# A change to a kernel

A Trainium2 kernel in raw Bass. Each change is traced through the code before it is run; then its result is given, and at the end why.

## The inputs

From the reference program:

~~~python
kernel_name = 'mk_adj_preln_d2_adj_256_422be1'
~~~

The reference program's inputs, by name, type and shape:

~~~text
x: float32 [64, 256, 256]
adj: float32 [64, 256, 256]
L0_gnn_W: float32 [256, 256]
L0_gnn_b: float32 [256]
L1_gnn_w_se: float32 [3, 256]
L1_gnn_b_se: float32 [3]
L1_gnn_conv1_w: float32 [256, 256, 1]
L1_gnn_bn1_g: float32 [256]
L1_gnn_bn1_b: float32 [256]
L1_gnn_bn1_m: float32 [256]
L1_gnn_bn1_v: float32 [256]
L1_gnn_conv2_w: float32 [256, 256, 17]
L1_gnn_bn2_g: float32 [256]
L1_gnn_bn2_b: float32 [256]
L1_gnn_bn2_m: float32 [256]
L1_gnn_bn2_v: float32 [256]
L1_gnn_w_msg: float32 [256, 256]
L1_gnn_b_msg: float32 [256]
L1_gnn_w_ih: float32 [768, 512]
L1_gnn_b_ih: float32 [768]
L1_gnn_w_hh: float32 [768, 256]
L1_gnn_b_hh: float32 [768]
~~~

## The kernel

This version passes the check below. Parts that the changes do not touch are left out, as marked.

~~~python
import math
from contextlib import ExitStack
import numpy as np
import concourse.bass as bass
from concourse import mybir
F32 = mybir.dt.float32
F32R = mybir.dt.float32r
ACT = mybir.ActivationFunctionType
ALU = mybir.AluOpType
AX_X = mybir.AxisListType.X
NT = 80
NF = NT // 2
TILE = 64
EPS = 1e-5
TINY = 1e-30
def bins():
    return [(0, False), (NF, False)] + [(f, im) for f in range(1, NF) for im in (False, True)]
def dft_table():
    t = np.arange(128)[:, None]
    out = []
    for shift in (72, 8, -56, -120):
        s = t + shift
        inside = (s >= 0) & (s < NT)
        for f, im in bins():
            v = -np.sin(2 * np.pi * f * s / NT) if im else np.cos(2 * np.pi * f * s / NT)
            out.append(np.where(inside, v, 0.0))
    return np.ascontiguousarray(np.concatenate(out, axis=1).astype(np.float32))
def idft_table():
    g = np.zeros((4 * NT, 256))
    s = np.arange(TILE) + 8
    for j in range(4):
        for r, (f, im) in enumerate(bins()):
            v = -np.sin(2 * np.pi * f * s / NT) if im else np.cos(2 * np.pi * f * s / NT)
            g[j * NT + r, j * TILE:j * TILE + TILE] = v * ((1.0 if f in (0, NF) else 2.0) / NT)
    last = np.zeros((128, 64))
    last[:64] = g[256:320, 192:256]
    return np.ascontiguousarray(np.concatenate([g[:128, :128], g[128:256, 64:256], last], axis=1).astype(np.float32))
def tap_table():
    k = np.arange(17) - 8
    out = np.zeros((7, 17, 4, 20, 7))
    for r, (f, im) in enumerate(bins()):
        v = np.sin(2 * np.pi * k * f / NT) if im else np.cos(2 * np.pi * k * f / NT)
        for o in range(7):
            out[o, :, r // 20, r % 20, o] = v
    of = np.repeat(np.eye(7), 17, axis=0)
    return np.ascontiguousarray(np.concatenate([out.reshape(119, 560), of], axis=1).astype(np.float32))
class Place:
    def __init__(self, nc, at):
        self.nc, self.at = nc, at
    def __call__(self, name, shape, dt=F32):
        t = self.nc.alloc_sbuf_tensor_at(name, shape, dt, offset=self.at)
        self.at += -(-4 * math.prod(shape[1:]) // 32) * 32
        return t
    def hl(self, name, shape):
        return [self(f"{name}{h}", shape, F32R) for h in "hl"]
class Engine:
    def __init__(self, e):
        self.e, self.past = e, {}
    def wait_ge(self, sem, v):
        if v > self.past.get(sem.name, 0):
            self.past[sem.name] = v
            self.e.wait_ge(sem, v)
def mm3(lhs, rhs, o, first, last, pairs):
    n = 3 * len(pairs)
    i = 0
    for l, r in pairs:
        for a, c in ((0, 0), (0, 1), (1, 0)):
            yield lhs[a][l], rhs[c][r], o, first and i == 0, last and i == n - 1
            i += 1
def multiply(e, steps):
    for l, r, o, start, stop in steps:
        done = e.matmul(o, l, r, start=start, stop=stop, skip_group_check=True)
    return done
NAMES = """
half one ident_in col_in eye2_in w0_in b0_in tt_in w1_in se_in bm_in ft_in gt_in taps_in s2t
consts crs diag rows normrow w1s chi clo ones taps
ldx0 ldx1 ldx2 ldx3 lda st0 ag0a ag0 deg0 degm rs0 dd sd sbias hd hdhi hdlo ajt raw ah ajhi ajlo agg aghi aglo
out0 u x2 sx20 sx21 st1 ag1a ag1 rs1 n1b xn xnt xt sxt xxhi xxlo s uv cm0 cm1 tcm0 tcm1 h1 mshi mslo
dist af am axhi axlo nmp nm snm dft0 dft1 xe0 xe1 sxh0 sxh1
unit wev0 wev1 lxh0 lxh1 xhi xlo whi wlo wneg frq ye0 ye1 sy0 sy1 sy2 sy3
lwg0 lwg1 lwg2 lwg3 lwg4 lwg5 wghi wg ly0 ly1 ly2 lxn0 lxn1 lnm0 lnm1 nmhi nmlov nmlop xnhi xnlov xnlop
idf xct xchi xclo ghn gr gin gz gn tr v w nn tz dl e oo lx20 lx21 ot osb so0 so1
""".split()
def gnn_kernel(nc, x, adj, w0t, w1mt, wset, wgt, w2r, bc, cols, ftab, gtab, ttab, eye, out):
    NB = x.shape[0]
    NP, NG = NB // 2, NB // 4
    NW = -(-256 // 7)
    UNITS = 2 * -(-NW // 3)
    x_v = x.rearrange("b (t p) c -> b p t c", p=128)
    adj_v = adj.rearrange("b (t p) m -> b p t m", p=128)
    out_v = out.rearrange("b (t p) c -> b p t c", p=128)
    x2_d = nc.dram_tensor("x2_d", (NB, 128, 512), F32, kind="Internal").ap()
    xh_d = nc.dram_tensor("xh_d", (NG, 128, 2, NT * 16), F32, kind="Internal").ap()
    xn_d = nc.dram_tensor("xn_d", (NP, 128, 2, 2, 256), F32, kind="Internal").ap()
    y_d = nc.dram_tensor("y_d", (NB, 4 * NT, 256), F32, kind="Internal").ap()
    nm_d = nc.dram_tensor("nm_d", (NB, 128, 512), F32, kind="Internal").ap()
    with ExitStack() as ctx:
        S = {n: ctx.enter_context(nc.semaphore(n)) for n in NAMES}
        P = [ctx.enter_context(nc.psum_tensor(f"P{i}", [128, 512], F32)) for i in range(8)]
# ... lines 100 to 104 left out
        gt = keep("gt", [128, 384])
# ... lines 106 to 109 left out
        taps = keep("taps", [119, NW, 256])
# ... lines 111 to 117 left out
        yt = [third(f"yt{i}", [128, 3, 256]) for i in range(2)]
        p1, p2, p3 = Place(nc, keep.at), Place(nc, keep.at), Place(nc, keep.at)
        hdx = p1.hl("hdx", [128, 2, 256])
        ajh = [p1(f"ajh{i}", [128, 512], F32R) for i in range(2)]
        ajl = [p1(f"ajl{i}", [128, 512], F32R) for i in range(2)]
        hd = p1("hd", [128, 2, 256])
        ah = p1("ah", [128, 512])
        xs = [p1(f"x{i}", [128, 2, 256]) for i in range(4)]
        a_ = p1("a", [128, 2, 256])
        eye2 = p1("eye2", [128, 512])
        w0 = p1.hl("w0", [128, 2, 256])
        w1m = p1.hl("w1m", [128, 2, 512])
        wse = p1.hl("wse", [128, 2, 128])
        b0 = p1("b0", [128, 256])
        b1m = p1("b1m", [128, 512])
        half = p1("half", [128, 4])
        s2t = p1("s2t", [119, NW])
        sm = [p1(f"sm{i}", [128, 64]) for i in range(7)]
        at = [p1(f"at{i}", [128, 512]) for i in range(6)]
        ag = p1.hl("ag", [128, 512])
        x2 = [p1(f"x2{i}", [128, 2, 256]) for i in range(2)]
        xn = p1("xn", [128, 2, 256])
        xt = p1("xt", [128, 512])
        xx = p1.hl("xx", [128, 512])
        stage = Place(nc, p1.at)
        st_w0 = stage("st_w0", [128, 2, 256])
        st_w1 = stage("st_w1", [128, 2, 512])
        st_se = stage("st_se", [128, 2, 128])
        ones = stage("ones", [128, 128])
        diag = stage("diag", [128, 6, 128])
        s1r = stage("s1r", [128, 256])
        s2r = stage("s2r", [128, 7 * NW])
# ... lines 150 to 177 left out
        TURNS = NB + 8
        def loaded(b, ring):
            return 16 * (b // ring + 1)
        def parts(b):
            return min(7, 256 - 7 * b)
        def live(i, lag, n=NB):
            return 0 <= i - lag < n
        def first_sync(e, i):
            if live(i, 8):
                b = i - 8
                e.wait_ge(S["nm"], b + 1)
                e.e.dma_start(nm_d[b], nm[:, :]).then_inc(S["snm"], 16)
            if live(i, 0):
                e.wait_ge(S["x2"], i - 3)
                e.e.dma_start(xs[i % 4][:, :, :], x_v[i]).then_inc(S[f"ldx{i % 4}"], 16)
                e.wait_ge(S["ajt"], i)
                e.wait_ge(S["deg0"], i)
                e.e.dma_start(a_[:, :, :], adj_v[i]).then_inc(S["lda"], 16)
            if live(i, 4):
                b = i - 4
                e.wait_ge(S["x2"], b + 1)
                e.e.dma_start(x2_d[b], x2[b % 2][:, :, :].rearrange("p t c -> p (t c)")).then_inc(S[f"sx2{b % 2}"], 16)
            if live(i, 5):
                b = i - 5
                e.wait_ge(S["xt"], b + 1)
                e.e.dma_start(xn_d[b // 2][:, :, b % 2, :],
                              xt[:, :].rearrange("p (c t) -> p c t", c=2)).then_inc(S["sxt"], 16)
            if live(i, 8) and i % 4 == 3:
                g = (i - 8) // 4
                e.wait_ge(S["xe0"], 4 * g + 4)
                e.wait_ge(S["xe1"], 4 * g + 4)
                e.e.dma_start(xh_d[g], xst[g % 2][:, :, :, :].rearrange("p c r t -> p c (r t)")).then_inc(
                    S[f"sxh{g % 2}"], 16)
        def spectrum_out(e, b, c):
            g, j = b // 4, b % 4
            src = P[(AJ, OUT0)[c]][:, 0:4 * NT].rearrange("p (j r) -> p r j", j=4)
            dst = xst[g % 2][:, c, :, 4 * j:4 * j + 4]
            e.wait_ge(S[f"dft{c}"], b + 1)
            e.wait_ge(S[f"sxh{g % 2}"], 16 * (g // 2))
            if c == 0:
                e.e.copy(dst, src).then_inc(S["xe0"], 1)
            else:
                e.e.tensor_copy(dst, src).then_inc(S["xe1"], 1)
        def first_scalar(e, i):
            if live(i, 2):
                b = i - 2
                e.wait_ge(S["hd"], b + 1)
                e.wait_ge(S["agg"], b)
                e.e.copy(hdx[0][:, :, :], hd[:, :, :]).then_inc(S["hdhi"], 1)
# ... lines 227 to 268 left out
            if live(i, 5):
                b = i - 5
                e.wait_ge(S["s"], b + 1)
                e.wait_ge(S["dist"], b)
                e.wait_ge(S["col_in"], 16)
                e.wait_ge(S["ones"], 1)
                e.e.activation(uv[0:32, :, :], P[SXN][0:32, 0:256].unsqueeze(1).broadcast_to((32, 2, 256)),
# ... lines 276 to 297 left out
                    t = e.e.activation(hd[:, n, :], xs[b % 4][:, n, :], ACT.Relu,
                                       bias=m[:, 34 + n:35 + n], scale=m[:, 32 + n:33 + n])
                t.then_inc(S["hd"], 1)
            if live(i, 6):
                b = i - 6
                e.wait_ge(S["tcm0"], b + 1)
                e.wait_ge(S["tcm1"], b + 1)
                e.wait_ge(S["dft1"], b - 1)
                e.e.activation(h1[b % 2][:, :, :], tcm[:, :, 0:256], ACT.Relu).then_inc(S["h1"], 1)
            if live(i, 4):
                b = i - 4
                e.wait_ge(S["xnt"], b + 1)
                e.wait_ge(S["sxt"], 16 * b)
                e.wait_ge(S["xxhi"], b)
                e.e.copy(xt[:, :], P[SXN][:, :]).then_inc(S["xt"], 1)
        def norm(e, m, base, aggregated, done, b):
            st = m[:, base:base + 12].rearrange("p (t s) -> p t s", t=2)
            mv = m[:, base + 12:base + 16].rearrange("p (t s) -> p t s", t=2)
            for i in range(2):
                t = e.e.bn_aggr(mv[:, i, :], st[:, i, :])
            t.then_inc(aggregated, 1)
            e.wait_ge(aggregated, b + 1)
            e.e.tensor_scalar(m[:, base + 16:base + 18], mv[:, :, 0], -1.0, None, ALU.mult)
            e.e.tensor_scalar(m[:, base + 18:base + 20], mv[:, :, 1], EPS, None, ALU.add).then_inc(done, 1)
        def first_vector(e, i):
            if live(i, 2):
                b = i - 2
                e.wait_ge(S["hdhi"], b + 1)
                e.wait_ge(S["agg"], b)
                e.e.tensor_tensor(hdx[1][:, :, :], hd[:, :, :], hdx[0][:, :, :], ALU.subtract).then_inc(S["hdlo"], 1)
            if live(i, 6):
                b = i - 6
                e.wait_ge(S["cm0"], b + 1)
                e.wait_ge(S["mslo"], b)
                e.wait_ge(S["h1"], b)
                e.wait_ge(S["normrow"], 2)
                e.wait_ge(S["bm_in"], 16)
                e.e.tensor_tensor(tcm[:, 0, :], P[CM0][:, :], b1m[:, :], ALU.add).then_inc(S["tcm0"], 1)
            if live(i, 5):
                b = i - 5
# ... lines 338 to 340 left out
                e.wait_ge(S["s"], b)
                e.e.tensor_tensor(xx[1][:, :], P[SXN][:, :], xx[0][:, :], ALU.subtract).then_inc(S["xxlo"], 1)
            if live(i, 1):
                b = i - 1
                e.wait_ge(S["raw"], b + 1)
                e.wait_ge(S["ajlo"], b)
                e.wait_ge(S["eye2_in"], 16)
                e.e.tensor_tensor(ah[:, :], P[AJ][:, :], eye2[:, :], ALU.add).then_inc(S["ah"], 1)
            if live(i, 0):
                b = i
                m = sm[b % 7]
                st = m[:, 0:12].rearrange("p (t s) -> p t s", t=2)
                e.wait_ge(S[f"ldx{b % 4}"], loaded(b, 4))
                e.wait_ge(S["hd"], b - 6)
                e.wait_ge(S["u"], b - 6)
# ... lines 356 to 359 left out
            if live(i, 3):
# ... lines 361 to 365 left out
                e.wait_ge(S["xn"], b - 1)
                e.wait_ge(S["b0_in"], 16)
                for n in range(2):
                    t = e.e.scalar_tensor_tensor(
# ... lines 370 to 372 left out
            if live(i, 0):
                b = i
                m = sm[b % 7]
                e.wait_ge(S["lda"], 16 * (b + 1))
                e.e.tensor_reduce(m[:, 22:24], a_[:, :, :], AX_X, ALU.add).then_inc(S["deg0"], 1)
                e.wait_ge(S["deg0"], b + 1)
                e.e.tensor_scalar(m[:, 24:26], m[:, 22:24], -1.0, None, ALU.is_gt)
                e.e.tensor_scalar(m[:, 20:22], m[:, 22:24], 1.0, TINY, ALU.add, ALU.max).then_inc(S["degm"], 1)
            if live(i, 3):
                b = i - 3
                o = x2[b % 2]
                e.wait_ge(S["u"], b + 1)
                e.wait_ge(S[f"ldx{b % 4}"], loaded(b, 4))
                e.e.scalar_tensor_tensor(out=o[:, :, :], in0=o[:, :, :], scalar=0.0, in1=xs[b % 4][:, :, :],
                                         op0=ALU.max, op1=ALU.add).then_inc(S["x2"], 1)
            if live(i, 6):
                b = i - 6
                e.wait_ge(S["mshi"], b + 1)
                e.wait_ge(S["nmp"], b)
                e.e.scalar_tensor_tensor(out=ms[1][:, :, :], in0=tcm[:, :, 256:512], scalar=0.0, in1=ms[0][:, :, :],
                                         op0=ALU.max, op1=ALU.subtract).then_inc(S["mslo"], 1)
            if live(i, 2):
                b = i - 2
                e.wait_ge(S["aghi"], b + 1)
                e.wait_ge(S["out0"], b)
                e.e.tensor_tensor(ag[1][:, :], P[AG][:, :], ag[0][:, :], ALU.subtract).then_inc(S["aglo"], 1)
            if live(i, 7):
                spectrum_out(e, i - 7, 1)
            if live(i, 3):
                b = i - 3
                st = sm[b % 7][:, 40:52].rearrange("p (t s) -> p t s", t=2)
                e.wait_ge(S["x2"], b + 1)
                for n in range(2):
                    t = e.e.bn_stats(st[:, n, :], x2[b % 2][:, n, :])
                t.then_inc(S["st1"], 1)
            if live(i, 0):
                e.wait_ge(S["st0"], i + 1)
                norm(e, sm[i % 7], 0, S["ag0a"], S["ag0"], i)
            if live(i, 3):
                b = i - 3
                e.wait_ge(S["st1"], b + 1)
                norm(e, sm[b % 7], 40, S["ag1a"], S["ag1"], b)
            if live(i, 5):
                b = i - 5
                e.wait_ge(S["cm1"], b + 1)
                e.wait_ge(S["mslo"], b)
                e.wait_ge(S["h1"], b)
                e.e.tensor_tensor(tcm[:, 1, :], P[CM1][:, :], b1m[:, :], ALU.add).then_inc(S["tcm1"], 1)
        def first_gpsimd(e, i):
            if live(i, 4):
                b = i - 4
                m = sm[b % 7]
                e.wait_ge(S["ag1"], b + 1)
                e.e.tensor_tensor(m[:, 36:38], m[:, 58:60], half[:, 0:2], ALU.pow).then_inc(S["rs1"], 1)
                e.wait_ge(S["rs1"], b + 1)
                e.e.tensor_tensor(m[:, 38:40], m[:, 56:58], m[:, 36:38], ALU.mult).then_inc(S["n1b"], 1)
            if live(i, 1):
                b = i - 1
                m = sm[b % 7]
                e.wait_ge(S["ag0"], b + 1)
                e.wait_ge(S["degm"], b + 1)
                e.e.tensor_tensor(m[:, 26:30], m[:, 18:22], half[:, 0:4], ALU.pow).then_inc(S["rs0"], 1)
                e.wait_ge(S["rs0"], b + 1)
                e.e.tensor_tensor(m[:, 30:32], m[:, 28:30], m[:, 24:26], ALU.mult).then_inc(S["dd"], 1)
                e.wait_ge(S["dd"], b + 1)
                e.e.tensor_tensor(m[:, 32:34], m[:, 26:28], m[:, 30:32], ALU.mult).then_inc(S["sd"], 1)
                e.wait_ge(S["sd"], b + 1)
                e.e.tensor_tensor(m[:, 34:36], m[:, 16:18], m[:, 32:34], ALU.mult).then_inc(S["sbias"], 1)
            if live(i, 6):
                b = i - 6
                e.wait_ge(S["af"], b + 1)
                e.wait_ge(S["raw"], b + 1)
                e.e.tensor_tensor(af[:, :], af[:, :], at[b % 6][:, :], ALU.mult).then_inc(S["am"], 1)
                e.wait_ge(S["axhi"], b + 1)
                e.wait_ge(S["nmp"], b)
                e.e.tensor_tensor(ax[1][:, :], af[:, :], ax[0][:, :], ALU.subtract).then_inc(S["axlo"], 1)
            if live(i, 1):
                b = i - 1
                e.wait_ge(S["ajhi"], b + 1)
                e.wait_ge(S["agg"], b - 1)
                e.e.tensor_tensor(ajl[b % 2][:, :], ah[:, :], ajh[b % 2][:, :], ALU.subtract).then_inc(S["ajlo"], 1)
            if live(i, 12, NW):
                j = i - 12
                e.wait_ge(S["taps_in"], 32)
                e.wait_ge(S["s2t"], 2)
                n = 17 * parts(j)
                e.e.tensor_scalar(taps[0:n, j, :], taps[0:n, j, :], s2t[0:n, j:j + 1], None,
                                  ALU.mult).then_inc(S["taps"], 1)
        def first_tensor(e, i):
            if live(i, 1):
                b = i - 1
                e.wait_ge(S["lda"], 16 * (b + 1))
                e.wait_ge(S["ident_in"], 16)
                e.wait_ge(S["ah"], b)
                e.wait_ge(S["xe0"], b - 6)
                for m in range(2):
                    for n in range(2):
                        t = e.e.transpose(P[AJ][:, m * 256 + n * 128:m * 256 + n * 128 + 128],
                                          a_[:, n, m * 128:m * 128 + 128], ident[:, :])
# ... lines 472 to 510 left out
            if live(i, 5):
# ... lines 512 to 515 left out
                multiply(e.e, mm3([{c: h[:, c, :] for c in range(2)} for h in wse],
                                  [{c: h[:, c * 256:c * 256 + 256] for c in range(2)} for h in xx],
                                  P[SXN][:, 0:256], True, True, [(0, 0), (1, 1)])).then_inc(S["s"], 1)
            if live(i, 7):
                b = i - 7
                e.wait_ge(S["h1"], b + 1)
                e.wait_ge(S["ft_in"], 16)
                for c, k, freed in ((0, AJ, "ah"), (1, OUT0, "u")):
                    e.wait_ge(S[freed], min(b + (7, 5)[c], NB))
# ... lines 525 to 531 left out
            if live(i, 5):
                b = i - 5
                for k, n, name, freed in ((CM1, 1, "cm1", "tcm1"), (CM0, 0, "cm0", "tcm0")):
                    e.wait_ge(S[freed], b)
                    multiply(e.e, mm3([{c: h[:, c * 256 + n * 128:c * 256 + n * 128 + 128] for c in range(2)}
                                       for h in xx],
                                      [{c: h[:, c, :] for c in range(2)} for h in w1m],
                                      P[k][:, :], True, True, [(0, 0), (1, 1)])).then_inc(S[name], 1)
            if live(i, 4):
                b = i - 4
# ... lines 542 to 557 left out
        def unit_parts(n):
            m = n % UNITS
            j = 3 * (m % (UNITS // 2))
            return m // (UNITS // 2), j, min(3, NW - j)
        def filter_unit(e, n):
            part = n // UNITS
            c, j0, turns = unit_parts(n)
            k = 4 + n % 4
            e.wait_ge(S["taps"], NW)
            e.wait_ge(S["tt_in"], 16)
            e.wait_ge(S[f"wev{n % 2}"], n // 2 - 1)
# ... lines 569 to 589 left out
                e.e.tensor_copy(dst, src).then_inc(S["wev1"], 1)
        def units_in(f, chunk):
            part, m = f // 10, 2 * (f % 10) + chunk
            if part == 3 or m >= 18:
                return range(0)
            return range(UNITS * (part + 1) + UNITS * m // 18, UNITS * (part + 1) + UNITS * (m + 1) // 18)
        def load_spectra(e, q):
            for n in range(2):
                e.wait_ge(S[f"sxh{n}"], 16 * (NG // 2))
            e.wait_ge(S["xhi"], 2 * q - 2)
            e.wait_ge(S["xlo"], 2 * q - 2)
            for c in range(2):
                e.e.dma_start(xl[q % 2][:, 16 * c:16 * c + 16, :],
                              xh_d[:, :, c, 64 * q:64 * q + 64].rearrange("g p r -> p g r")).then_inc(
                                  S[f"lxh{q % 2}"], 16)
        def bin_of(f, c):
            return xl[f // 2 % 2][:, 16 * c:16 * c + 16, 32 * (f % 2):32 * (f % 2) + 32].rearrange(
                "p g (q t) -> p q g t", q=2)
        def by_group(t, c):
            return t[:, c, :, :].rearrange("p q (g t) -> p q g t", g=16)
        def spectra_hi(e, f):
            e.wait_ge(S[f"lxh{f // 2 % 2}"], 2 * loaded(f // 2, 2))
            e.wait_ge(S["frq"], 2 * f - 2)
            for c in range(2):
                t = e.e.copy(by_group(xh[f % 2][0], c), bin_of(f, c))
            t.then_inc(S["xhi"], 1)
        def spectra_lo(e, f):
            e.wait_ge(S["xhi"], f + 1)
            e.wait_ge(S["frq"], 2 * f - 2)
            for c in range(2):
                t = e.e.tensor_tensor(by_group(xh[f % 2][1], c), bin_of(f, c), by_group(xh[f % 2][0], c), ALU.subtract)
            t.then_inc(S["xlo"], 1)
        def weights_of(f):
            return wf[f // 10 % 2][:, 2 * (f % 10):2 * (f % 10) + 2, :, :]
        def both(t):
            return t[:, :, 1:3, :].rearrange("p c q o -> p q c o")
        def weights_hi(e, f):
            for n in range(2):
                e.wait_ge(S[f"wev{n}"], UNITS // 2 * (f // 10 + 1))
            e.wait_ge(S["frq"], 2 * f - 2)
            e.e.copy(both(wh[f % 2][0]), weights_of(f)).then_inc(S["whi"], 1)
        def weights_lo(e, f):
            h, l = wh[f % 2]
            e.wait_ge(S["whi"], f + 1)
            e.wait_ge(S["frq"], 2 * f - 2)
            e.e.tensor_tensor(both(l), weights_of(f), both(h), ALU.subtract).then_inc(S["wlo"], 1)
            e.wait_ge(S["wlo"], f + 1)
            for t in (h, l):
                d = e.e.tensor_scalar(t[:, :, 0, :], t[:, :, 2, :], -1.0, None, ALU.mult)
            d.then_inc(S["wneg"], 1)
        def freq(e, f, chunk):
            n = 2 * f + chunk
            o = P[n % 4]
            e.wait_ge(S["xhi"], f + 1)
            e.wait_ge(S["xlo"], f + 1)
            e.wait_ge(S["whi"], f + 1)
            e.wait_ge(S["wneg"], f + 1)
            e.wait_ge(S[f"ye{chunk}"], f - 1)
            xb, wb = xh[f % 2], wh[f % 2]
            def x_(h, c, q):
                return xb[h][:, c, q, 128 * chunk:128 * chunk + 128]
# ... lines 651 to 656 left out
            else:
                for c in range(2):
                    for q in range(2):
                        t = multiply(e.e, mm3([{0: x_(h, c, q)} for h in range(2)],
                                              [{0: w[:, c, 1 - q:3 - q, :].rearrange("p q o -> p (q o)")} for w in wb],
                                              o[:, :], c == 0 and q == 0, c == 1 and q == 1, [(0, 0)]))
            t.then_inc(S["frq"], 1)
        def freq_out(e, f, chunk):
            n = 2 * f + chunk
            e.wait_ge(S["frq"], n + 1)
            e.wait_ge(S[f"sy{n % 4}"], 16 * (n // 4))
            if chunk == 0:
                e.e.copy(yo[n % 4][:, :], P[n % 4][:, :]).then_inc(S["ye0"], 1)
            else:
                e.e.tensor_copy(yo[n % 4][:, :], P[n % 4][:, :]).then_inc(S["ye1"], 1)
        def freq_store(e, f, chunk):
            n = 2 * f + chunk
            e.wait_ge(S[f"ye{chunk}"], f + 1)
            dst = y_d[32 * chunk:32 * chunk + 32].rearrange("b (j r) o -> (b j) r o", j=4)[:, 2 * f:2 * f + 2, :]
            e.e.dma_start(dst, yo[n % 4][:, :].rearrange("p (r o) -> p r o", r=2)).then_inc(S[f"sy{n % 4}"], 16)
        def load_wg(e, c):
            e.wait_ge(S["whi"], 30)
            e.wait_ge(S["wlo"], 30)
            e.e.dma_start(raw_wg[c][:, :], wgt.rearrange("(k p) n -> k p n", p=128)[c]).then_inc(S[f"lwg{c}"], 16)
        def load_y(e, b):
            e.wait_ge(S["idf"], b - 2)
            for n in (b // 32, b // 32 + 2):
                e.wait_ge(S[f"sy{n}"], 16 * (2 * NF // 4))
            e.e.dma_start(yt[b % 3][:, 0:2, :],
                          y_d[b][0:256].rearrange("(k p) o -> p k o", p=128)).then_inc(S[f"ly{b % 3}"], 16)
            e.e.dma_start(yt[b % 3][0:64, 2, :], y_d[b][256:320]).then_inc(S[f"ly{b % 3}"], 16)
        def load_pair(e, p):
            e.wait_ge(S["whi"], 30)
            e.wait_ge(S["wlo"], 30)
            e.wait_ge(S["dl"], 2 * (p - 1))
            e.e.dma_start(xnf[p % 2][:, :, :, :], xn_d[p]).then_inc(S[f"lxn{p % 2}"], 16)
        def load_nm(e, b):
            e.wait_ge(S["whi"], 30)
            e.wait_ge(S["wlo"], 30)
            e.wait_ge(S["nmlov"], min(b - 1, 2))
            e.wait_ge(S["nmlop"], b - 3)
            e.e.dma_start(nms[b % 2][:, :, :].rearrange("p c t -> p (c t)"), nm_d[b]).then_inc(S[f"lnm{b % 2}"], 16)
        def load_x2(e, b):
            e.wait_ge(S[f"so{b % 2}"], 16 * (b // 2))
            e.e.dma_start(x2l[b % 2][:, :], x2_d[b]).then_inc(S[f"lx2{b % 2}"], 16)
        def store_out(e, b):
            e.wait_ge(S["osb"], b + 1)
            e.e.dma_start(out_v[b], x2l[b % 2][:, :].rearrange("p (t c) -> p t c", t=2)).then_inc(S[f"so{b % 2}"], 16)
        def split_wg_hi(e, c):
            e.wait_ge(S[f"lwg{c}"], 16)
            e.wait_ge(S["unit"], 4 * UNITS)
            e.e.copy(wg[0][:, c, :], raw_wg[c][:, :]).then_inc(S["wghi"], 1)
        def split_wg_lo(e, c):
            e.wait_ge(S["wghi"], c + 1)
            e.wait_ge(S["unit"], 4 * UNITS)
            e.e.tensor_tensor(wg[1][:, c, :], raw_wg[c][:, :], wg[0][:, c, :], ALU.subtract).then_inc(S["wg"], 1)
        def split_nm_hi(e, b):
            p, n = b // 2, b % 2
            e.wait_ge(S[f"lnm{b % 2}"], loaded(b, 2))
            e.wait_ge(S["gz"], 2 * (p - 1))
            e.e.copy(nmx[p % 2][0][:, :, n * 256:n * 256 + 256], nms[b % 2][:, :, :]).then_inc(S["nmhi"], 1)
        def split_nm_lo(e, b, done):
            p, n = b // 2, b % 2
            o = [h[:, :, n * 256:n * 256 + 256] for h in nmx[p % 2]]
            e.wait_ge(S["nmhi"], b + 1)
            e.wait_ge(S["gz"], 2 * (p - 1))
            e.e.tensor_tensor(o[1], nms[b % 2][:, :, :], o[0], ALU.subtract).then_inc(done, 1)
        def split_xn_hi(e, p):
            e.wait_ge(S[f"lxn{p % 2}"], loaded(p, 2))
            e.wait_ge(S["gz"], 2 * (p - 1))
            e.e.copy(xnx[p % 2][0][:, :, :],
                     xnf[p % 2][:, :, :, :].rearrange("p c i t -> p c (i t)")).then_inc(S["xnhi"], 1)
        def split_xn_lo(e, p, done):
            o = xnx[p % 2]
            e.wait_ge(S["xnhi"], p + 1)
            e.wait_ge(S["gz"], 2 * (p - 1))
            e.e.tensor_tensor(o[1][:, :, :], xnf[p % 2][:, :, :, :].rearrange("p c i t -> p c (i t)"),
                              o[0][:, :, :], ALU.subtract).then_inc(done, 1)
        def idft_bank(b):
            return 4 + b % 2
        def idft(e, b):
            k = idft_bank(b)
            e.wait_ge(S[f"ly{b % 3}"], 2 * loaded(b, 3))
            e.wait_ge(S["gt_in"], 16)
            e.wait_ge(S["xct"], b - 1)
            y = yt[b % 3]
            for o in range(2):
                for j, (n, first, last, g) in enumerate(((128, 0, 128, 0), (128, 64, 256, 128), (64, 192, 256, 320))):
                    t = e.e.matmul(P[k][:, o * 256 + first:o * 256 + last], y[0:n, j, o * 128:o * 128 + 128],
                                   gt[0:n, g:g + last - first], start=j == 0, stop=j == 2, skip_group_check=True)
            t.then_inc(S["idf"], 1)
        def branch_vector(e, b):
            p, n = b // 2, b % 2
            t, o = xct[b % 2], xcx[p % 2]
            e.wait_ge(S["idf"], b + 1)
            e.wait_ge(S[f"lxn{p % 2}"], loaded(p, 2))
            e.wait_ge(S["xclo"], b - 1)
            e.wait_ge(S["xchi"], b - 1)
            for c in range(2):
                d = e.e.scalar_tensor_tensor(out=t[:, c, :], in0=P[idft_bank(b)][:, c * 256:c * 256 + 256],
                                             scalar=b2[:, c:c + 1], in1=xnf[p % 2][:, c, n, :],
                                             op0=ALU.add, op1=ALU.add)
            d.then_inc(S["xct"], 1)
            e.wait_ge(S["xchi"], b + 1)
            e.wait_ge(S["gz"], 2 * (p - 1))
            e.e.scalar_tensor_tensor(out=o[1][:, :, n, :], in0=t[:, :, :], scalar=0.0, in1=o[0][:, :, n, :],
                                     op0=ALU.max, op1=ALU.subtract).then_inc(S["xclo"], 1)
        def branch_scalar(e, b):
            p, n = b // 2, b % 2
            e.wait_ge(S["xct"], b + 1)
            e.wait_ge(S["gz"], 2 * (p - 1))
            e.e.activation(xcx[p % 2][0][:, :, n, :], xct[b % 2][:, :, :], ACT.Relu).then_inc(S["xchi"], 1)
        HN, R, IN, Z = 0, 1, 2, 3
        def gate(e, p, o, k, n, blocks, first, last):
            xc = [h[:, :, :, :].rearrange("p c i t -> p c (i t)") for h in xcx[p % 2]]
            mov = [{**{c: xc[h][:, c, :] for c in range(2)}, **{2 + c: nmx[p % 2][h][:, c, :] for c in range(2)},
                    **{4 + c: xnx[p % 2][h][:, c, :] for c in range(2)}} for h in range(2)]
            w = [{c: h[:, c, n * 256 + o * 128:n * 256 + o * 128 + 128] for c in range(6)} for h in wg]
            return multiply(e.e, mm3(w, mov, P[k][:, :], first, last, [(c, c) for c in blocks]))
        def gates_tensor(e, p, o, middle, late):
# ... lines 777 to 781 left out
            e.wait_ge(S["gn"], n)
            gate(e, p, o, HN, 2, [4, 5], True, True).then_inc(S["ghn"], 1)
            e.wait_ge(S["nmhi"], 2 * p + 2)
            e.wait_ge(S["nmlov"], 2)
# ... lines 786 to 790 left out
            e.wait_ge(S["xclo"], 2 * p + 2)
            gate(e, p, o, R, 0, [0, 1], False, True).then_inc(S["gr"], 1)
            e.wait_ge(S["w"], n)
            gate(e, p, o, IN, 2, [2, 3, 0, 1], True, True).then_inc(S["gin"], 1)
            late()
            e.wait_ge(S["tz"], n)
            gate(e, p, o, Z, 1, [4, 5, 2, 3, 0, 1], True, True).then_inc(S["gz"], 1)
        def gates_scalar(e, p, o, middle, late):
            n = 2 * p + o
# ... lines 800 to 813 left out
        def gates_vector(e, p, o, late):
# ... lines 815 to 817 left out
            e.e.scalar_tensor_tensor(out=gn[:, :], in0=tr[:, :], scalar=1.0, in1=gn[:, :],
                                     op0=ALU.add, op1=ALU.mult).then_inc(S["v"], 1)
            e.wait_ge(S["v"], n + 1)
            e.wait_ge(S["gin"], n + 1)
            e.e.tensor_tensor(gn[:, :], gn[:, :], P[IN][:, :], ALU.add).then_inc(S["w"], 1)
            late()
            e.wait_ge(S["nn"], n + 1)
            e.e.tensor_tensor(tr[:, :], xnf[p % 2][:, o, :, :].rearrange("p i t -> p (i t)"), nn[:, :],
                              ALU.subtract).then_inc(S["dl"], 1)
            e.wait_ge(S["dl"], n + 1)
            e.wait_ge(S["tz"], n + 1)
            e.e.scalar_tensor_tensor(out=tz[:, :], in0=tz[:, :], scalar=1.0, in1=tr[:, :],
                                     op0=ALU.add, op1=ALU.mult).then_inc(S["e"], 1)
            e.wait_ge(S["e"], n + 1)
            e.wait_ge(S["ot"], 2 * p - 2)
            e.e.scalar_tensor_tensor(out=oo[p % 2][:, o, :, :].rearrange("p i t -> p (i t)"), in0=tz[:, :],
                                     scalar=0.5, in1=nn[:, :], op0=ALU.mult, op1=ALU.add).then_inc(S["oo"], 1)
        def out_bank(b):
            return 6 + b % 2
        def out_tensor(e, b):
            p, n = b // 2, b % 2
            e.wait_ge(S["oo"], 2 * p + 2)
            e.wait_ge(S["osb"], b - 1)
            for t in range(2):
                for o in range(2):
                    d = e.e.transpose(P[out_bank(b)][:, t * 256 + o * 128:t * 256 + o * 128 + 128],
                                      oo[p % 2][:, o, n, t * 128:t * 128 + 128], ident[:, :])
            d.then_inc(S["ot"], 1)
        def out_vector(e, b):
            e.wait_ge(S["ot"], b + 1)
            e.wait_ge(S[f"lx2{b % 2}"], loaded(b, 2))
            e.e.tensor_tensor(x2l[b % 2][:, :], P[out_bank(b)][:, :], x2l[b % 2][:, :], ALU.add).then_inc(S["osb"], 1)
        def first_stage_done(e):
            for name in ("nm", "nmp", "axlo", "axhi", "h1", "mslo", "cm0", "cm1", "s", "xxlo"):
                e.wait_ge(S[name], NB)
            for name in ("sx20", "sx21"):
                e.wait_ge(S[name], 16 * (NB // 2))
            for name in ("sxt", "snm"):
                e.wait_ge(S[name], 16 * NB)
            for name in ("xe0", "xe1"):
                e.wait_ge(S[name], NB)
            for name in ("sxh0", "sxh1"):
                e.wait_ge(S[name], 16 * (NG // 2))
        block = ctx.enter_context(nc.Block())
        def gates_at(f):
            return f - 32 if 32 <= f < 38 else None
        @block.sync
        def _(sync):
            e = Engine(sync)
            sync.dma_start(ident[:, :], eye[:, 0:128]).then_inc(S["ident_in"], 16)
            first_sync(e, 0)
            sync.dma_start(col[:, 0:29], cols).then_inc(S["col_in"], 16)
            sync.dma_start(eye2[:, :], eye).then_inc(S["eye2_in"], 16)
            first_sync(e, 1)
            sync.dma_start(st_w0[:, :, :], w0t.rearrange("(k p) n -> p k n", p=128)).then_inc(S["w0_in"], 16)
            sync.dma_start(b0[:, :], bc[:, 0, :]).then_inc(S["b0_in"], 16)
            first_sync(e, 2)
            sync.dma_start(st_w1[:, :, :], w1mt.rearrange("(k p) n -> p k n", p=128)).then_inc(S["w1_in"], 16)
            sync.dma_start(st_se[:, :, :], wset.rearrange("(k p) n -> p k n", p=128)).then_inc(S["se_in"], 16)
            sync.dma_start(b1m[:, 256:512], bc[:, 1, :]).then_inc(S["bm_in"], 16)
            first_sync(e, 3)
            sync.dma_start(ft[:, :], ftab).then_inc(S["ft_in"], 16)
            sync.dma_start(gt[:, :], gtab).then_inc(S["gt_in"], 16)
            sync.dma_start(tt_w[:, :], ttab).then_inc(S["tt_in"], 16)
            for i in range(4, TURNS):
                first_sync(e, i)
                if i == 8:
                    n = 119 * (NW - 1)
                    sync.dma_start(taps[:, 0:NW - 1, :],
                                   w2r[0:n].rearrange("(j p) c -> p j c", p=119)).then_inc(S["taps_in"], 16)
                    sync.dma_start(taps[0:256 * 17 - n, NW - 1, :], w2r[n:256 * 17]).then_inc(S["taps_in"], 16)
            first_stage_done(e)
            for q in range(2):
                load_spectra(e, q)
            for f in range(NF):
                if f % 2 == 0 and f // 2 + 1 < NF // 2 and f:
                    load_spectra(e, f // 2 + 1)
                if f == 30:
                    for c in range(6):
                        load_wg(e, c)
                    load_pair(e, 0)
                    for b in range(2):
                        load_nm(e, b)
                for chunk in range(2):
                    freq_store(e, f, chunk)
            for b in range(3):
# ... lines 904 to 928 left out
        def _(scalar):
            e = Engine(scalar)
            for i in range(3):
                first_scalar(e, i)
            e.wait_ge(S["w0_in"], 16)
            scalar.copy(w0[0][:, :, :], st_w0[:, :, :]).then_inc(S["chi"], 1)
            first_scalar(e, 3)
            e.wait_ge(S["rows"], 1)
            scalar.copy(s1r[:, :], P[CM1][:, 0:256])
            scalar.copy(b1m[:, 0:256], P[CM1][:, 256:512])
            e.wait_ge(S["rows"], 2)
            scalar.copy(s2r[:, 0:256], P[CM0][:, 0:256])
            scalar.copy(s2r[:, 256:7 * NW], P[CM0][:, 0:7 * NW - 256]).then_inc(S["normrow"], 2)
            e.wait_ge(S["w1s"], 1)
            scalar.copy(w1m[0][:, :, :], st_w1[:, :, :]).then_inc(S["chi"], 1)
            e.wait_ge(S["se_in"], 16)
            scalar.copy(wse[0][:, :, :], st_se[:, :, :]).then_inc(S["chi"], 1)
            e.wait_ge(S["clo"], 3)
            e.wait_ge(S["s2t"], 2)
            for i in range(4, TURNS):
                first_scalar(e, i)
            for n in range(0, UNITS, 2):
                unit_out(e, n)
            first_stage_done(e)
            weights_hi(e, 0)
            spectra_hi(e, 0)
            for f in range(NF):
                if f + 1 < NF:
                    spectra_hi(e, f + 1)
                    weights_hi(e, f + 1)
                for n in units_in(f, 0):
                    if n % 2 == 0:
                        unit_out(e, n)
                freq_out(e, f, 0)
                for n in units_in(f, 1):
                    if n % 2 == 0:
                        unit_out(e, n)
                if gates_at(f) is not None:
                    split_wg_hi(e, gates_at(f))
                if f == 38:
                    split_xn_hi(e, 0)
                    for n in range(2):
                        split_nm_hi(e, n)
            e.wait_ge(S["frq"], 2 * NF)
            gates_scalar(e, 0, 0, lambda: (branch_scalar(e, 0), branch_scalar(e, 1)), lambda: None)
            for p in range(NP):
                b, more = 2 * p, p + 1 < NP
                if p:
                    gates_scalar(e, p, 0, lambda: None, lambda: None)
                if more:
                    split_xn_hi(e, p + 1)
                    split_nm_hi(e, b + 2)
                    split_nm_hi(e, b + 3)
                    branch_scalar(e, b + 2)
                gates_scalar(e, p, 1, lambda: None, lambda: branch_scalar(e, b + 3) if more else None)
        @block.vector
        def _(vector):
# ... lines 986 to 988 left out
            e.wait_ge(S["chi"], 1)
            vector.tensor_tensor(w0[1][:, :, :], st_w0[:, :, :], w0[0][:, :, :], ALU.subtract).then_inc(S["clo"], 1)
            first_vector(e, 3)
            e.wait_ge(S["col_in"], 16)
            vector.tensor_scalar(cold[:, 20:24], col[:, 12:16], EPS, None, ALU.add).then_inc(S["consts"], 1)
            e.wait_ge(S["crs"], 1)
            vector.tensor_tensor(cold[:, 0:4], cold[:, 0:4], col[:, 0:4], ALU.mult).then_inc(S["consts"], 1)
            e.wait_ge(S["consts"], 2)
            vector.tensor_tensor(cold[:, 4:8], cold[:, 0:4], col[:, 8:12], ALU.mult).then_inc(S["consts"], 1)
            e.wait_ge(S["consts"], 3)
            vector.tensor_tensor(cold[:, 4:8], col[:, 4:8], cold[:, 4:8], ALU.subtract).then_inc(S["consts"], 1)
            vector.tensor_tensor(cold[:, 8:12], col[:, 16:20], col[:, 22:26], ALU.add).then_inc(S["consts"], 1)
            e.wait_ge(S["consts"], 5)
            vector.tensor_scalar(cold[:, 8:12], cold[:, 8:12], 0.5, None, ALU.mult)
            vector.tensor_scalar(cold[:, 12:14], col[:, 26:28], 0.5, None, ALU.mult)
            e.wait_ge(S["ident_in"], 16)
            for n, k in enumerate((0, 1, 4, 5, 2, 3)):
                t = vector.tensor_scalar(diag[:, n, :], ident[:, :], cold[:, k:k + 1], None, ALU.mult)
            t.then_inc(S["diag"], 1)
            e.wait_ge(S["normrow"], 2)
            e.wait_ge(S["w1_in"], 16)
            for k in range(2):
                t = vector.tensor_tensor(st_w1[:, k, 0:256], st_w1[:, k, 0:256], s1r[:, :], ALU.mult)
            t.then_inc(S["w1s"], 1)
            e.wait_ge(S["tt_in"], 16)
            vector.tensor_tensor(s2m[:, :, :], s2r[0:119, :].rearrange("p (j o) -> p j o", o=7),
                                 tt_w[:, 560:567].unsqueeze(1).broadcast_to((119, NW, 7)), ALU.mult).then_inc(S["s2t"], 1)
            e.wait_ge(S["s2t"], 1)
            vector.tensor_reduce(s2t[:, :], s2m[:, :, :], AX_X, ALU.add).then_inc(S["s2t"], 1)
            e.wait_ge(S["chi"], 2)
            vector.tensor_tensor(w1m[1][:, :, :], st_w1[:, :, :], w1m[0][:, :, :], ALU.subtract).then_inc(S["clo"], 1)
            e.wait_ge(S["chi"], 3)
            vector.tensor_tensor(wse[1][:, :, :], st_se[:, :, :], wse[0][:, :, :], ALU.subtract).then_inc(S["clo"], 1)
            e.wait_ge(S["clo"], 3)
            e.wait_ge(S["s2t"], 2)
            vector.memset(uv[32:64, 0, :], -0.5)
            vector.memset(uv[64:96, 1, :], -0.5).then_inc(S["ones"], 1)
# ... lines 1026 to 1031 left out
            for f in range(NF):
# ... lines 1033 to 1043 left out
                if f == 38:
                    split_xn_lo(e, 0, S["xnlov"])
                    for n in range(2):
                        split_nm_lo(e, n, S["nmlov"])
            e.wait_ge(S["frq"], 2 * NF)
            branch_vector(e, 0)
            branch_vector(e, 1)
            for p in range(NP):
                b, more = 2 * p, p + 1 < NP
                gates_vector(e, p, 0, lambda: None)
                if more:
                    branch_vector(e, b + 2)
                if p:
                    out_vector(e, b - 2)
                    out_vector(e, b - 1)
                gates_vector(e, p, 1, lambda: branch_vector(e, b + 3) if more else None)
            out_vector(e, NB - 2)
            out_vector(e, NB - 1)
        @block.gpsimd
        def _(gpsimd):
            e = Engine(gpsimd)
            gpsimd.memset(half[:, :], -0.5).then_inc(S["half"], 1)
            gpsimd.memset(ones[:, :], 1.0).then_inc(S["one"], 1)
            e.wait_ge(S["half"], 1)
            for i in range(4):
                first_gpsimd(e, i)
            e.wait_ge(S["consts"], 1)
            gpsimd.tensor_tensor(cold[:, 0:4], cold[:, 20:24], half[:, 0:4], ALU.pow).then_inc(S["crs"], 1)
            e.wait_ge(S["clo"], 3)
            e.wait_ge(S["s2t"], 2)
            for i in range(4, TURNS):
                first_gpsimd(e, i)
            first_stage_done(e)
            for f in range(NF):
                spectra_lo(e, f)
            e.wait_ge(S["frq"], 2 * NF)
            for p in range(NP - 1):
                split_xn_lo(e, p + 1, S["xnlop"])
                split_nm_lo(e, 2 * p + 2, S["nmlop"])
                split_nm_lo(e, 2 * p + 3, S["nmlop"])
        @block.tensor
        def _(tensor):
            e = Engine(tensor)
            for i in range(4):
                first_tensor(e, i)
            e.wait_ge(S["diag"], 1)
            e.wait_ge(S["one"], 1)
            for n in range(4):
                t = tensor.matmul(P[CM1][:, n * 128:n * 128 + 128], ones[:, :], diag[:, n, :],
                                  start=True, stop=True, skip_group_check=True)
            t.then_inc(S["rows"], 1)
            for n in range(2):
                t = tensor.matmul(P[CM0][:, n * 128:n * 128 + 128], ones[:, :], diag[:, 4 + n, :],
                                  start=True, stop=True, skip_group_check=True)
            t.then_inc(S["rows"], 1)
            e.wait_ge(S["normrow"], 2)
            for i in range(4, TURNS):
                first_tensor(e, i)
            for name in ("aglo", "uv", "xxlo", "tcm0", "tcm1"):
                e.wait_ge(S[name], NB)
            for n in range(UNITS):
                filter_unit(e, n)
            for name in ("xe0", "xe1", "nm", "af"):
                e.wait_ge(S[name], NB)
            for f in range(NF):
                for chunk in range(2):
                    freq(e, f, chunk)
                    for n in units_in(f, chunk):
                        filter_unit(e, n)
            for n in range(2):
                e.wait_ge(S[f"ye{n}"], NF)
                e.wait_ge(S[f"wev{n}"], 2 * UNITS)
            for p in range(NP):
                b, more = 2 * p, p + 1 < NP
                gates_tensor(e, p, 0, lambda: None if b else (idft(e, 0), idft(e, 1)), lambda: None)
                if more:
                    idft(e, b + 2)
                if p:
                    out_tensor(e, b - 2)
                    out_tensor(e, b - 1)
                gates_tensor(e, p, 1, lambda: None, lambda: idft(e, b + 3) if more else None)
            out_tensor(e, NB - 2)
            out_tensor(e, NB - 1)
def kernel(**inputs):
# ... lines 1128 to 1133 left out
    for base in (0, 32, 64):
# ... lines 1135 to 1157 left out
    args = [nc.dram_tensor(n, v.shape, mybir.dt.from_np(v.dtype), kind="ExternalInput").ap()
            for n, v in arrays.items()]
    out = nc.dram_tensor("out", a["x"].shape, F32, kind="ExternalOutput").ap()
# ... lines 1161 to 1164 left out
~~~

## The check

Each version is built for the chip and then run in the instruction-level simulator with its race detector on. The run must end, and the outputs must be finite and agree with the reference within bounds. A version can fail by a data race, a semaphore race, a deadlock, NaN or inf, wrong values, a read of memory that it has not written, or a refusal by the build. The simulator fills memory that was never written with NaN and refuses most reads of bytes that still belong to an earlier tile. The race detector takes semaphore waits and drains, with what follows from them, as order. Queue order serves between TensorE's matmuls and transposes, except in the row-tile case below; on another engine it does not order a compute instruction's write after an earlier compute instruction's read, whatever the distance. It also counts as data races, when nothing orders them, two engines on one PSUM bank and 32-partition quadrant, reads included; two matmuls from different row tiles of one tiling mode into one bank and quadrant; and two Pool instructions in which different Q7 cores both read or both write the same 16 partitions, the cores being counted from each operand's start partition. A wait on an engine's compute instruction covers its earlier compute instructions. Most reads of SBUF or PSUM bytes last written under another tensor's name are refused, padding included.

## Change 1, to the kernel above

~~~diff
--- before.py
+++ after.py
@@ -72,12 +72,12 @@
         done = e.matmul(o, l, r, start=start, stop=stop, skip_group_check=True)
     return done
 NAMES = """
-half one ident_in col_in eye2_in w0_in b0_in tt_in w1_in se_in bm_in ft_in gt_in taps_in s2t
+half one ident_in col_in eye2_in w0_in b0_in tt_in w1_in se_in bm_in ft_in gt_in tap0 tap1 tap2 tap3 s2t
 consts crs diag rows normrow w1s chi clo ones taps
 ldx0 ldx1 ldx2 ldx3 lda st0 ag0a ag0 deg0 degm rs0 dd sd sbias hd hdhi hdlo ajt raw ah ajhi ajlo agg aghi aglo
 out0 u x2 sx20 sx21 st1 ag1a ag1 rs1 n1b xn xnt xt sxt xxhi xxlo s uv cm0 cm1 tcm0 tcm1 h1 mshi mslo
 dist af am axhi axlo nmp nm snm dft0 dft1 xe0 xe1 sxh0 sxh1
-unit wev0 wev1 lxh0 lxh1 xhi xlo whi wlo wneg frq ye0 ye1 sy0 sy1 sy2 sy3
+unit yz wev0 wev1 lxh0 lxh1 xhi xlo whi wlo wneg frq ye0 ye1 sy0 sy1 sy2 sy3
 lwg0 lwg1 lwg2 lwg3 lwg4 lwg5 wghi wg ly0 ly1 ly2 lxn0 lxn1 lnm0 lnm1 nmhi nmlov nmlop xnhi xnlov xnlop
 idf xct xchi xclo ghn gr gin gz gn tr v w nn tz dl e oo lx20 lx21 ot osb so0 so1
 """.split()
@@ -131,6 +131,7 @@
         b0 = p1("b0", [128, 256])
         b1m = p1("b1m", [128, 512])
         half = p1("half", [128, 4])
+        guard = p1("guard", [128, 4])
         s2t = p1("s2t", [119, NW])
         sm = [p1(f"sm{i}", [128, 64]) for i in range(7)]
         at = [p1(f"at{i}", [128, 512]) for i in range(6)]
@@ -208,6 +209,11 @@
                 e.wait_ge(S["xe1"], 4 * g + 4)
                 e.e.dma_start(xh_d[g], xst[g % 2][:, :, :, :].rearrange("p c r t -> p c (r t)")).then_inc(
                     S[f"sxh{g % 2}"], 16)
+            if live(i, 8, NW):
+                j = i - 8
+                n = 17 * parts(j)
+                e.wait_ge(S["taps"], j - 3)
+                e.e.dma_start(taps[0:n, j, :], w2r[119 * j:119 * j + n]).then_inc(S[f"tap{j % 4}"], 16)
         def spectrum_out(e, b, c):
             g, j = b // 4, b % 4
             src = P[(AJ, OUT0)[c]][:, 0:4 * NT].rearrange("p (j r) -> p r j", j=4)
@@ -310,15 +316,12 @@
                 e.wait_ge(S["sxt"], 16 * b)
                 e.wait_ge(S["xxhi"], b)
                 e.e.copy(xt[:, :], P[SXN][:, :]).then_inc(S["xt"], 1)
-        def norm(e, m, base, aggregated, done, b):
+        def norm(e, m, base, done):
             st = m[:, base:base + 12].rearrange("p (t s) -> p t s", t=2)
             mv = m[:, base + 12:base + 16].rearrange("p (t s) -> p t s", t=2)
             for i in range(2):
                 t = e.e.bn_aggr(mv[:, i, :], st[:, i, :])
-            t.then_inc(aggregated, 1)
-            e.wait_ge(aggregated, b + 1)
-            e.e.tensor_scalar(m[:, base + 16:base + 18], mv[:, :, 0], -1.0, None, ALU.mult)
-            e.e.tensor_scalar(m[:, base + 18:base + 20], mv[:, :, 1], EPS, None, ALU.add).then_inc(done, 1)
+            t.then_inc(done, 1)
         def first_vector(e, i):
             if live(i, 2):
                 b = i - 2
@@ -407,22 +410,28 @@
                 t.then_inc(S["st1"], 1)
             if live(i, 0):
                 e.wait_ge(S["st0"], i + 1)
-                norm(e, sm[i % 7], 0, S["ag0a"], S["ag0"], i)
+                norm(e, sm[i % 7], 0, S["ag0"])
             if live(i, 3):
                 b = i - 3
                 e.wait_ge(S["st1"], b + 1)
-                norm(e, sm[b % 7], 40, S["ag1a"], S["ag1"], b)
+                norm(e, sm[b % 7], 40, S["ag1"])
             if live(i, 5):
                 b = i - 5
                 e.wait_ge(S["cm1"], b + 1)
                 e.wait_ge(S["mslo"], b)
                 e.wait_ge(S["h1"], b)
                 e.e.tensor_tensor(tcm[:, 1, :], P[CM1][:, :], b1m[:, :], ALU.add).then_inc(S["tcm1"], 1)
+        def moments(e, m, base, done):
+            mv = m[:, base + 12:base + 16].rearrange("p (t s) -> p s t", t=2)
+            e.e.tensor_tensor(m[:, base + 16:base + 18], guard[:, 0:2], mv[:, 0, :], ALU.subtract)
+            e.e.tensor_tensor(m[:, base + 18:base + 20], guard[:, 2:4], mv[:, 1, :], ALU.add).then_inc(done, 1)
         def first_gpsimd(e, i):
             if live(i, 4):
                 b = i - 4
                 m = sm[b % 7]
                 e.wait_ge(S["ag1"], b + 1)
+                moments(e, m, 40, S["ag1a"])
+                e.wait_ge(S["ag1a"], b + 1)
                 e.e.tensor_tensor(m[:, 36:38], m[:, 58:60], half[:, 0:2], ALU.pow).then_inc(S["rs1"], 1)
                 e.wait_ge(S["rs1"], b + 1)
                 e.e.tensor_tensor(m[:, 38:40], m[:, 56:58], m[:, 36:38], ALU.mult).then_inc(S["n1b"], 1)
@@ -430,6 +439,8 @@
                 b = i - 1
                 m = sm[b % 7]
                 e.wait_ge(S["ag0"], b + 1)
+                moments(e, m, 0, S["ag0a"])
+                e.wait_ge(S["ag0a"], b + 1)
                 e.wait_ge(S["degm"], b + 1)
                 e.e.tensor_tensor(m[:, 26:30], m[:, 18:22], half[:, 0:4], ALU.pow).then_inc(S["rs0"], 1)
                 e.wait_ge(S["rs0"], b + 1)
@@ -453,7 +464,7 @@
                 e.e.tensor_tensor(ajl[b % 2][:, :], ah[:, :], ajh[b % 2][:, :], ALU.subtract).then_inc(S["ajlo"], 1)
             if live(i, 12, NW):
                 j = i - 12
-                e.wait_ge(S["taps_in"], 32)
+                e.wait_ge(S[f"tap{j % 4}"], loaded(j, 4))
                 e.wait_ge(S["s2t"], 2)
                 n = 17 * parts(j)
                 e.e.tensor_scalar(taps[0:n, j, :], taps[0:n, j, :], s2t[0:n, j:j + 1], None,
@@ -738,12 +749,13 @@
             k = idft_bank(b)
             e.wait_ge(S[f"ly{b % 3}"], 2 * loaded(b, 3))
             e.wait_ge(S["gt_in"], 16)
+            e.wait_ge(S["yz"], 1)
             e.wait_ge(S["xct"], b - 1)
             y = yt[b % 3]
             for o in range(2):
-                for j, (n, first, last, g) in enumerate(((128, 0, 128, 0), (128, 64, 256, 128), (64, 192, 256, 320))):
-                    t = e.e.matmul(P[k][:, o * 256 + first:o * 256 + last], y[0:n, j, o * 128:o * 128 + 128],
-                                   gt[0:n, g:g + last - first], start=j == 0, stop=j == 2, skip_group_check=True)
+                for j, (first, last, g) in enumerate(((0, 128, 0), (64, 256, 128), (192, 256, 320))):
+                    t = e.e.matmul(P[k][:, o * 256 + first:o * 256 + last], y[:, j, o * 128:o * 128 + 128],
+                                   gt[:, g:g + last - first], start=j == 0, stop=j == 2, skip_group_check=True)
             t.then_inc(S["idf"], 1)
         def branch_vector(e, b):
             p, n = b // 2, b % 2
@@ -881,11 +893,6 @@
             sync.dma_start(tt_w[:, :], ttab).then_inc(S["tt_in"], 16)
             for i in range(4, TURNS):
                 first_sync(e, i)
-                if i == 8:
-                    n = 119 * (NW - 1)
-                    sync.dma_start(taps[:, 0:NW - 1, :],
-                                   w2r[0:n].rearrange("(j p) c -> p j c", p=119)).then_inc(S["taps_in"], 16)
-                    sync.dma_start(taps[0:256 * 17 - n, NW - 1, :], w2r[n:256 * 17]).then_inc(S["taps_in"], 16)
             first_stage_done(e)
             for q in range(2):
                 load_spectra(e, q)
@@ -1062,7 +1069,9 @@
         @block.gpsimd
         def _(gpsimd):
             e = Engine(gpsimd)
-            gpsimd.memset(half[:, :], -0.5).then_inc(S["half"], 1)
+            gpsimd.memset(half[:, :], -0.5)
+            gpsimd.memset(guard[:, 0:2], 0.0)
+            gpsimd.memset(guard[:, 2:4], EPS).then_inc(S["half"], 1)
             gpsimd.memset(ones[:, :], 1.0).then_inc(S["one"], 1)
             e.wait_ge(S["half"], 1)
             for i in range(4):
@@ -1076,6 +1085,13 @@
             first_stage_done(e)
             for f in range(NF):
                 spectra_lo(e, f)
+            e.wait_ge(S["whi"], 30)
+            e.wait_ge(S["wlo"], 30)
+            e.wait_ge(S["xlo"], NF)
+            for t in yt:
+                d = gpsimd.memset(t[64:128, 2, :], 0.0)
+            d.then_inc(S["yz"], 1)
+            e.wait_ge(S["yz"], 1)
             e.wait_ge(S["frq"], 2 * NF)
             for p in range(NP - 1):
                 split_xn_lo(e, p + 1, S["xnlop"])
~~~

### Trace

1. Hunks in order.
   - NAMES: `taps_in` becomes `tap0..tap3`; `yz` is added.
   - `guard` [128, 4] is added in p1, 32 bytes, between `half` and `s2t`.
   - `first_sync`: one DMA per tap block j at turn j+8.
   - `norm`: Vector keeps only `bn_aggr`; the two `tensor_scalar`s and the `aggregated` wait go.
   - `moments`: two Pool `tensor_tensor`s per batch and base, signalling `ag0a`/`ag1a`.
   - The tap scale waits `tap{j%4}`.
   - `idft`: waits `yz`; the third matmul uses 128 rows in place of 64.
   - The two bulk tap DMAs go.
   - Pool: memsets of `guard`, and after `spectra_lo` memsets of `yt[*][64:128, 2, :]`.

2. Semaphore count. The eight lines of NAMES now hold 18, 10, 25, 25, 14, 18, 21 and 23 names, 154 in all. The Trainium skill page "Trainium Architecture" gives 256 per core. `taps_in` has no printed user left. p1 grows by 32 bytes; `keep.at` is not printed, so no sum can be formed.

3. Tap block bounds. NW = 37. For j=0 rows 0:119; for j=18 rows 2142:2261; for j=36 `parts(36)` = min(7, 4) = 4, n = 68, rows 4284:4352 into `taps[0:68, 36, :]`. The old code used the same rows and partitions. The last load is at turn 44 and the last scale at turn 48; TURNS is 72 for NB = 64 (`b // 32` and `y_d` in 32s agree), so all trips happen.

4. Can two tap DMAs share one semaphore wrongly? Load j=4 waits `taps` >= 1. Scale 0 waited `tap0` >= 16, so load 0 has fully landed before load 4 starts. Scale 4 waits `loaded(4,4)` = 32. For j=36: load waits `taps` >= 33, scale 32 waited `tap0` >= 144, and scale 36 waits 160. One DMA per semaphore is in flight at a time, and no wait can be met by other increments. Slice j is touched by its own DMA, then its scale, then the filter after `taps` >= NW. Closed.

5. Can sync's new wait deadlock? At turn i sync waits for scale i-12, which Pool issues at the end of its turn i. Pool's turn i needs `ag1` of i-4, `ag0` and `degm` of i-1, `af`/`raw`/`axhi` of i-6, `nmp` count i-6, `ajhi` of i-1 and `agg` count i-2, besides the tap scale's own waits. From sync these rest at most on x(i), a(i) and the stores of turn i: `snm` for batch i-8, `sxt` for i-5, `sx2` for i-4. All are issued before the tap line in `first_sync(i)`. The `sxh` need of `spectrum_out` for g at turn 4g+7 is the store of turn 4g+3. The first real wait is turn 12 (j=4), after `tt_in` and the constants were issued, so `s2t` can reach 2. No printed wait inside turn i needs sync's turn i+1. Parts of `first_scalar` and `first_tensor` are left out; the printed waits show no cycle.

6. `moments` values. `mv` is m[base+12:base+16] viewed as p s t: `mv[:, 0, :]` is elements 12 and 14 (means), `mv[:, 1, :]` is 13 and 15 (variances). Results are 0 - mean and EPS + var, as before. Outputs [128, 2] match; all operands are fp32 SBUF, legal on Pool. `guard` is written under its own name by two memsets, the last raising `half`; Pool waits `half` >= 1 before turn 0, and that wait covers the earlier memsets, including `half` itself.

7. Read after write on Pool: the second `tensor_tensor` raises `ag0a`, and Pool waits b+1 before the pow of m[18:22] and the later use of m[16:18]. The same holds for `ag1a` and m[56:60]. Its input comes from `bn_aggr` through `ag0`/`ag1`.

8. Reuse of sm after seven batches. Does Vector's `bn_aggr` of b+7 overwrite m[12:16] under Pool's read for b? At turn b+7 Vector waits `hd` >= b+1; the hd activation takes its bias and scale from m[32:36], which Pool writes after `moments`. The printed tail of hd reads them; its wait is in omitted lines but is untouched. For base 40, Vector in turn b+10 waits `xn` >= b+6, and xn of b needs `n1b`, made after `moments`. Pool's own write of m[56:60] for b+7 follows `ag1` of b+7, hence the same chain, so it does not lean on Pool queue order. The same argument through `ag0` covers m[16:18] against the `sbias` read.

9. Removed Vector waits on `ag0a`/`ag1a`. They also fenced earlier Vector instructions. Which Vector read before Vector write leaned on them? st of b is read by `bn_aggr` and rewritten at b+7: ordered through `ag0`, Pool, `hd`. x2[b%2] read by `bn_stats` is fenced by the `st1` wait that stays. `tcm` rewrites wait `mslo`. m[22:26] goes through `degm` and `sbias`. Nothing printed loses its order. Lines 356-359, 361-365 and 370-372 are omitted.

10. `idft` third matmul. It reads `y[:, 2, ...]` on 128 rows. Rows 0:64 come from `load_y`; rows 64:128 from the memset under the yt name, seen through `yz` >= 1. No DMA writes rows 64:128 of slice 2 again, so one memset per buffer lasts. `for t in yt` covers every buffer indexed by b % 3; only two are created in the printed line, and the rest must be in lines 150-177. `gt[:, 320:384]` is fully loaded: `last` is zeros((128, 64)) with only 64 rows filled. The added products are 0 × 0. The shape is K=128, M=128, N=64, inside one bank.

11. Do the memsets race with Pool neighbours? They start at partition 64, so Q7 cores counted from there differ from those of `spectra_lo`, which starts at 0. `e.wait_ge(S["xlo"], NF)` stands in front and `e.wait_ge(S["yz"], 1)` behind, before `split_xn_lo`. The three memsets among themselves use equal cores. `load_y` writes other partitions or slices, so its lack of a `yz` wait is harmless.

12. Do the memsets hit live bytes of an earlier occupant? The offsets of `third` are left out. The guards give: `wlo`/`whi` >= 30, so `wf[0]` is finished with; `xlo` >= 40 implies `xhi` >= 40, so all `xl` reads and loads are finished, and `frq` >= 76, so every filter unit matmul (the last at f=28) and read of `taps` is finished. Not covered would be `xh`, `wh` or `yo` of f = 38 and 39. The third-phase loads `load_wg`, `load_pair` and `load_nm` use the same `whi`/`wlo` 30 pair. Nothing printed puts yt over an uncovered buffer; this cannot be settled from these lines.

13. Can `yz` deadlock? It needs `whi`, `wlo`, `xlo`, none of which needs idft. Tensor's `idft(0)` comes after all of `freq`. Closed.

14. Weighing: no printed line gives a fault. The riskiest new access is the memset of `yt[64:128, 2, :]` over reused memory; it is closed against Pool by the `xlo` wait and against the earlier phases by `whi`/`wlo` >= 30 and `xlo` >= NF, with the placement unseen. The forecast is a pass, with a data race as the residual risk.

Verdict before the run: it passes the check (chance of passing: 80 in 100).

### Result

The version passed the check. It also gave the right result on a Trainium2 chip.

## Why change 1 passed

A near version failed with a data race:

~~~text
RaceCondition: Serialization hazard (Pool instruction with Q7 core 4 writing SBUF partitions 64-79 then Pool instruction with Q7 core 0 writing SBUF partitions 64-79): the earlier instruction is Pool instruction #959 and engine Pool is only synchronized with Pool instructions through #955 when the current instruction issues; two Q7 cores both reading, or both writing, the same 16 SBUF partitions at the same time can corrupt data and hang the Pool engine (seen on trn2 hardware). Make the Pool engine wait for the earlier instruction's completion before it issues the current one.
Earlier instruction:
[cut]
~~~

From that version to this one:

~~~diff
--- before.py
+++ after.py
@@ -1088,7 +1088,9 @@
             e.wait_ge(S["whi"], 30)
             e.wait_ge(S["wlo"], 30)
+            e.wait_ge(S["xlo"], NF)
             for t in yt:
                 d = gpsimd.memset(t[64:128, 2, :], 0.0)
             d.then_inc(S["yz"], 1)
+            e.wait_ge(S["yz"], 1)
             e.wait_ge(S["frq"], 2 * NF)
             for p in range(NP - 1):
~~~

The place most likely to break is the new Pool memset of `t[64:128, 2, :]`. Its cores are counted from partition 64, so core 0 writes 64-79. The `tensor_tensor` of `spectra_lo` starts at partition 0, so there core 4 writes 64-79. The rule, given by the message and by the check's text, is that two such Pool instructions need a completion wait between them. The Trainium skill's GPSIMD page agrees that consecutive Pool instructions are no barrier between cores.

`e.wait_ge(S["xlo"], NF)` keeps this right: it is met only when the last `spectra_lo` has completed. The near version lacked it. Its waits on `whi` and `wlo` concern Scalar and Vector work and leave the last Pool subtractions open. Its message shows exactly this order, core 4 first and then core 0, with #959 unfinished and Pool synchronized only through #955. The likely pair is the last `spectra_lo` subtraction and the first memset.

The other added wait, `e.wait_ge(S["yz"], 1)`, guards the reverse order, memset before `split_xn_lo`. `e.wait_ge(S["frq"], 2 * NF)` waits for TensorE and does not cover the memsets. No run isolates that side. For the data, `idft` waits `yz` before it reads rows 64:128, and the `gt` rows that meet them are zero.

The trace in hindsight. The forecast was right. Step 11 decided it: it names the differing start partitions and both waits around the memsets.

Step 12 is false in "Not covered would be `xh`, `wh` or `yo` of f = 38 and 39". `wf[1]` belongs there too: `weights_of(f)` reads `wf[f // 10 % 2]`, which is `wf[1]` for f = 30 to 39, and `frq` >= 76 proves only f up to 37 finished; and as `freq` of f = 37 waits only `ye` >= 36, `yo` of f = 36 and 37 belongs there as well.

The other counts recompute: 154 names, n = 68 for the last tap block, `tap0` at 144 and 160, turns 44 and 48.

Steps 5, 8, 9, 10 and 12 rest partly on left-out lines. For the simulator, the pass settles the placement doubt of step 12, the third `yt` buffer of step 10 and the unseen waits of steps 5, 8 and 9.

To carry over. When a Pool instruction on an operand starting at a partition other than 0 is added among Pool instructions starting at 0, check for a wait on Pool's own completion both before and after it. Waits on other engines' semaphores count only if they imply that those Pool instructions finished.
